# A change to a kernel

A Trainium2 kernel in raw Bass. Each change is traced through the code before it is run; then its result is given, and at the end why.

## The inputs

From the reference program:

~~~python
kernel_name = 'mk_adj_ffn_d1_adj_r2_0c1cb7'
~~~

The reference program's inputs, by name, type and shape:

~~~text
x: float32 [8192, 128]
adj: float32 [8192, 8192]
L0_gnn_W: float32 [128, 128]
L0_ffn_W_fx: float32 [512, 128]
L0_ffn_b_fx: float32 [512]
L0_ffn_W_x: float32 [512, 128]
L0_ffn_b_x: float32 [512]
L0_ffn_W_slice: float32 [64, 64]
L0_ffn_b_slice: float32 [64]
L0_ffn_temperature: float32 [1, 8, 1, 1]
L0_ffn_hy_in_w: float32 [1168, 512]
L0_ffn_hy_conv_w: float32 [640, 3]
L0_ffn_hy_conv_b: float32 [640]
L0_ffn_hy_dt_bias: float32 [8]
L0_ffn_hy_A_log: float32 [8]
L0_ffn_hy_D: float32 [8]
L0_ffn_hy_fcD_w: float32 [8, 512]
L0_ffn_hy_norm_w: float32 [512]
L0_ffn_hy_out_w: float32 [512, 512]
L0_ffn_out_w: float32 [128, 512]
L0_ffn_out_b: float32 [128]
~~~

## The kernel

This version passes the check below. Parts that the changes do not touch are left out, as marked.

~~~python
from collections import namedtuple
from contextlib import ExitStack, contextmanager
import concourse.bass as bass
from concourse import mybir
ALU = mybir.AluOpType
ACT = mybir.ActivationFunctionType
AX = mybir.AxisListType
F32 = mybir.dt.float32
F32R = mybir.dt.float32r
P = 128
D = 128
CH = 512
T4 = CH // P
RING = 4
H = 8
HD = 64
G = 64
HG = H * G
INNER = H * HD
NS = 64
CONV = INNER + 2 * NS
KW = 3
PROJ = 2 * INNER + 2 * NS + 2 * H
LN_EPS = 1e-5
EXP_MAX = 88.0
DECAY_MIN = -1.0e4
Chunk = namedtuple("Chunk", "n m J k last")
Seg = namedtuple("Seg", "rounds chunks")
class Steps:
    def __init__(self, sem, names):
        self.sem, self.names = sem, names.split()
    def value(self, name, rnd=0):
        return rnd * len(self.names) + self.names.index(name) + 1
def wait_step(eng, steps, name, rnd=0):
    eng.wait_ge(steps.sem, steps.value(name, rnd))
@contextmanager
def rounds(eng, count):
    if count == 1:
        yield 0
    else:
        with eng.Fori(0, count) as g:
            yield g
# ... lines 43 to 58 left out
        segs, k = [], 0
# ... lines 60 to 74 left out
def plan_second_reading(blocks, n, m):
    plan = []
    for I in reversed(range(blocks - 1)):
        a, b = divmod(I, RING)
        segs = []
        straight = RING - 1 - b
        if straight:
# ... lines 82 to 94 stand in the diff
    return plan, n, m
def gnn_slice_ffn(nc, x, adj, gnn_W, W_fx, b_fx, W_x, b_x, W_slice, b_slice, temperature, in_w, conv_w,
                  conv_b, dt_bias, A_log, Dp, fcD_w, norm_w, hy_out_w, out_w, out_b, out):
    N = x.shape[0]
    BL = N // CH
    TILES = N // P
    first_plan, n1, m1 = plan_first_reading(BL)
    second_plan, n2, m2 = plan_second_reading(BL, n1, m1)
    contracted_at = {}
    for segs in first_plan:
        for seg in segs:
            for r in range(seg.rounds):
                contracted_at.update((c.n + RING * r, c.m + RING * r) for c in seg.chunks if c.m is not None)
    n_at = {m: n for n, m in contracted_at.items()}
# ... lines 109 to 120 stand in the diff
        def psum(name, shape):
            return ctx.enter_context(nc.psum_tensor(name, shape, F32))
        def sem(name):
            return ctx.enter_context(nc.semaphore(name))
# ... lines 125 to 128 left out
        bank_c = psum("bank_c", [P, CH])
        a_ring = sb("a_ring", [P, RING, T4, CH])
        hi = sb("hi", [P, 4, 2 * CH], F32R)
        lo = sb("lo", [P, 4, 2 * CH], F32R)
        sup = sb("sup", [P, TILES, D])
        rows = sb("rows", [P, BL, CH])
        x1 = rows[:, :, :].rearrange("p b (t d) -> p (b t) d", d=D)
# ... lines 136 to 142 left out
        logit = sb("logit", [P, 2, HG])
        expd = sb("expd", [P, 2, HG])
        sw = sb("sw", [P, 2, HG])
        w_raw = sw
        in_wT = sb("in_wT", [P, INNER // P, PROJ])
# ... lines 148 to 162 left out
        bn = sb("bn", [P, T4, 6])
# ... lines 164 to 182 stand in the diff
        rtemp = sb("rtemp", [P, H])
        bsl = sb("bsl", [P, G])
        out_bc = sb("out_bc", [P, 1])
        sw_dram = nc.dram_tensor("sw_dram", [N, HG], F32, kind="Internal").ap()
        a_in = [sem(f"a_in{i}") for i in range(RING)]
        act_sum = sem("act_sum")
        dve_sum = sem("dve_sum")
        t_done = sem("t_done")
        hi_done = sem("hi_done")
        lo_done = sem("lo_done")
# ... lines 193 to 198 left out
        tiny_in = sem("tiny_in")
# ... lines 200 to 204 left out
        prep_v = Steps(sem("prep_v"), "stats aggr eps rstd norm")
        prep_a = Steps(sem("prep_a"), "sqrt")
# ... lines 207 to 231 stand in the diff
                  for r in range(INNER // P)]
# ... lines 233 to 264 left out
        L = G
        KC = INNER // P
        TTs = tmp(P, HG)
        snorm = tmp(L, H)
        snorm_e = tmp(L, H)
        rsnorm = tmp(L, H)
        b_fx_w = sb("b_fx_w", [L, INNER])
        norm_ww = sb("norm_ww", [L, INNER])
        st_b = tmp(L, H, HD)
        st_s = st_b
        u_tok = tmp(L, INNER)
# ... lines 276 to 282 stand in the diff
        cva = tmp(P, CK, L)
# ... lines 284 to 290 stand in the diff
        Cpad = tmp(NS, L + 2)
        x_tok = tmp(L, INNER)
        dtr = tmp(L, 2, H)
        dta = tmp(L, 2, H)
# ... lines 295 to 297 left out
        dtm = tmp(L, 2, H)
        dt = tmp(L, 2, H)
        dec = tmp(L, 2, H)
        decm = tmp(L, 2, H)
        dt_bw = sb("dt_bw", [L, H])
        a_lw = sb("a_lw", [L, H])
        a_cl = tmp(L, H)
        a_ex = tmp(L, H)
# ... lines 306 to 308 left out
        cb = [tmp(L, L) for _ in range(2)]
        cbh = [tmp(L, H, L) for _ in range(2)]
        dmix = dec_e
        dsum = dec_e[0]
        fcd = tmp(L, H)
        xf = u_tok.rearrange("p (h c) -> p h c", h=H)
        y_s = z_tok
        yg = ygn = ygw = y_s
        ygs = sb("ygs", [L, 1])
        ygm = sb("ygm", [L, 1])
        ygq = sb("ygq", [L, 1])
        ygr = sb("ygr", [L, 1])
        ygT = tmp(P, KC, L)
# ... lines 322 to 333 stand in the diff
        y_done = sem("y_done")
        y_out = [sem(f"y_out{i}") for i in range(2)]
        o_col = logit
        y_row = expd
        def lin(base, step, g):
            return base + step * g
        a_rows = adj.rearrange("(b t p) c -> b p t c", p=P, t=T4)
        x_rows = x.rearrange("(b t p) d -> b p t d", p=P, t=T4)
        sw_rows = sw_dram.rearrange("(b t p) c -> b p t c", p=P, t=T4)
        out_rows = out.rearrange("(b t p) d -> b p t d", p=P, t=T4)
# ... lines 344 to 349 stand in the diff
            (temp[:, :], wide(temperature.rearrange("a h b c -> (a h b c)"), P)),
# ... lines 351 to 363 left out
        TINY_FIRST = 3
        TINY = 16 * (len(tiny) - TINY_FIRST)
        block = ctx.enter_context(nc.Block())
        @block.sync
        def _(sp):
# ... lines 369 to 390 left out
            def load(n, slot, K, J):
                sp.dma_start(a_ring[:, slot], a_rows[K][:, :, bass.ds(J * CH, CH)]).then_inc(a_in[slot], 16)
            for K, segs in enumerate(first_plan):
# ... lines 394 to 398 left out
                for seg in segs:
                    with rounds(sp, seg.rounds) as g:
# ... lines 401 to 408 stand in the diff
                                if c.m is not None:
                                    sp.wait_ge(lo_done, lin(2 * (c.m - RING + 1), 2 * RING, g))
                                else:
                                    sp.wait_ge(act_sum, lin(old + 1, RING, g))
                                    sp.wait_ge(dve_sum, lin(old + 1, RING, g))
                            load(c.n, c.n % RING, K, lin(c.J, RING, g))
            load_x(BL)
            for I, segs in second_plan:
                load_x(2 * BL - 1 - I)
                for seg in segs:
                    with rounds(sp, seg.rounds) as g:
                        for c in seg.chunks:
                            if c.n < N0 + RING:
                                sp.wait_ge(act_sum, c.n - RING + 1)
# ... lines 423 to 447 stand in the diff
                if h == 0:
                    pe.wait_ge(a_in[n % RING], lin(16 * (n // RING + 1), 16, g))
                if m >= 1:
                    pe.wait_ge(lo_done, lin(2 * (m - 1) + h + 1, 2 * RING, g))
                for s in range(2):
                    for t in range(T4):
                        at = s * CH + t * P
                        col = (2 * h + s) * P
                        ins = pe.transpose(turned[h][:, at:at + P], a_ring[:, n % RING, t, col:col + P], ident[:, :])
                ins.then_inc(t_done, 1)
# ... lines 458 to 548 left out
            def slice_step(k, fins, g=0):
                R2 = RING // 2
                if 0 <= k < TILES:
                    pe.wait_ge(xa_done, lin(k + 1, R2, g))
                    wait_step(pe, fin_v, "add", fins - 1)
                    if k >= 1:
                        pe.wait_ge(xtc_done, lin(k, R2, g))
                    pe.transpose(bank_a[:, 0:P], xn_a[:, k % 2, :], ident[:, :]).then_inc(xt_done, 1)
                q = k - 1
                if 0 <= q < TILES:
                    if q >= 1:
                        pe.wait_ge(sm_done.sem, lin(sm_done.value("bias", q - 1), 3 * R2, g))
                    pe.wait_ge(xtc_done, lin(q + 1, R2, g))
                    pe.matmul(bank_c[:, :], xnT[:, q % 2, :], W_logT[:, :], start=True, stop=True).then_inc(lg_done, 1)
                q = k - 5
                if 0 <= q < TILES:
                    pe.wait_ge(sw_done.sem, lin(sw_done.value("weights", q), 2 * R2, g))
                    pe.wait_ge(xb_done, lin(q + 1, R2, g))
                    pe.matmul(bank_b[:, :], xn_b[:, q % 2, :], sw[:, q % 2, :], start=(q == 0), stop=(q == TILES - 1),
                              skip_group_check=True).then_inc(tt_done, 1)
            fins = 0
            for I, segs in second_plan:
                if fins == 0:
# ... lines 572 to 580 stand in the diff
                            last = i == len(segs) - 1 and j == len(seg.chunks) - 1
                            chunk_sums(c, last, None if last and I == 0 else c.n + 1, g)
# ... lines 583 to 594 stand in the diff
            wait_step(pe, sw_done, "total", TILES - 1)
# ... lines 596 to 598 left out
            wait_step(pe, MIX_A, "TT")
# ... lines 600 to 603 left out
            wait_step(pe, MIX_V, "u")
            for c in range(KC):
# ... lines 606 to 614 stand in the diff
                                    uT[:, c, :], start=(c == 0), stop=(c == KC - 1))
# ... lines 616 to 621 left out
            inc(ins)
# ... lines 623 to 628 stand in the diff
                ins = pe.matmul(acc[0:L, i * L:(i + 1) * L], xT[0:NS, KC, :], Cpad[:, at:at + L], start=True, stop=True)
# ... lines 630 to 633 left out
            for i, (w, name) in enumerate(((more, "rhs0"), (less, "rhs1"))):
                wait_step(pe, MIX_V, name)
                inc(pe.matmul(turned[i][0:L, 0:H * L], w[:, :], seg_rhs[i].rearrange("p a b -> p (a b)"),
                              start=True, stop=True))
            wait_step(pe, MIX_V, "dt_add")
# ... lines 639 to 644 stand in the diff
                                start=True, stop=True)
            inc(ins)
            wait_step(pe, MIX_V, "ygw")
# ... lines 648 to 650 left out
            wait_step(pe, MIX_V, "ygTc")
# ... lines 652 to 667 left out
            def last_block(r, n, m, g=0, final=False, start=False):
                for h in range(2):
# ... lines 670 to 672 left out
                        pe.wait_ge(ot_done, lin(r - 1, RING, g))
# ... lines 674 to 681 stand in the diff
            with rounds(pe, BL // RING - 2) as g:
# ... lines 683 to 688 left out
        def _(act):
            def high(m, h, g=0):
                act.wait_ge(t_done, lin(2 * m + h + 1, 2 * RING, g))
                if m >= 2:
                    act.wait_ge(mm_done, lin(2 * (m - 2) + h + 1, 2 * RING, g))
                act.activation(hi[:, 2 * (m % 2) + h, :], turned[h][:, :], ACT.Copy).then_inc(hi_done, 1)
# ... lines 695 to 756 left out
            def slice_step(k, g=0):
                R2 = RING // 2
                if 0 <= k < TILES:
                    act.wait_ge(xt_done, lin(k + 1, R2, g))
                    if k >= 2:
                        act.wait_ge(lg_done, lin(k - 1, R2, g))
# ... lines 763 to 774 stand in the diff
                        for c in seg.chunks:
# ... lines 776 to 779 left out
                                save_sums(BL - 1)
# ... lines 781 to 809 stand in the diff
            inc(act.activation(m_hi[:, :], bank_c[:, :], ACT.Copy))
            def finish_columns(r, g=0):
                act.wait_ge(mm_done, lin(2 * (m2 + r + 1), 2 * RING, g))
                if r >= 2:
                    act.wait_ge(nat_done, lin(r - 1, RING, g))
# ... lines 815 to 822 stand in the diff
                last_block(r, n, m)
# ... lines 824 to 828 left out
        def _(dve):
            def rest(m, h, g=0):
                dve.wait_ge(hi_done, lin(2 * m + h + 1, 2 * RING, g))
                slot = 2 * (m % 2) + h
                dve.tensor_tensor(lo[:, slot, :], turned[h][:, :], hi[:, slot, :], ALU.subtract).then_inc(lo_done, 1)
# ... lines 834 to 905 left out
            def finish(f):
# ... lines 907 to 914 left out
                dve.tensor_tensor(nat[:, :, :], bank_a[:, :].rearrange("p (t d) -> p t d", t=T4),
                                  sup[:, I * T4:(I + 1) * T4, :], ALU.add).then_inc(fin_v.sem, 1)
                wait_step(dve, fin_v, "add", f)
                dve.scalar_tensor_tensor(out=nat[:, :, :], in0=nat[:, :, :], scalar=0.0,
                                         in1=dcol[:, I * T4:(I + 1) * T4].unsqueeze(2).to_broadcast([P, T4, D]),
                                         op0=ALU.max, op1=ALU.mult).then_inc(fin_v.sem, 1)
                wait_step(dve, fin_v, "relu", f)
                i = BL + f
# ... lines 923 to 928 stand in the diff
                if 0 <= q < TILES:
                    lt = logit[:, q % 2, :].rearrange("p (h g) -> p h g", h=H)
                    dve.wait_ge(lg_done, lin(q + 1, R2, g))
                    if q >= 2:
                        dve.wait_ge(exp_done, lin(q - 1, R2, g))
# ... lines 934 to 1020 stand in the diff
                wait_step(dve, MIX_A, name)
            def Tw(name):
                wait_step(dve, MIX_T, name)
            order = iter(MIX_V.names)
            def inc(name, ins):
                assert next(order) == name, name
# ... lines 1027 to 1034 stand in the diff
            inc("snorm_e", dve.tensor_scalar(snorm_e, snorm, 1e-5, None, ALU.add))
            V("snorm_e")
            inc("rsnorm", dve.reciprocal(rsnorm, snorm_e))
            inc("st_b", dve.tensor_tensor(st_b, b_fx_w[:, :].rearrange("p (h c) -> p h c", h=H),
                                          bc(snorm, [L, H, HD]), ALU.mult))
            V("st_b")
            Tw("st")
            inc("st_s", dve.tensor_tensor(st_s, bank_c[0:L, :].rearrange("p (h c) -> p h c", h=H), st_b, ALU.add))
            V("st_s")
# ... lines 1044 to 1053 stand in the diff
            inc("bpad", dve.tensor_copy(cpad[0:NS, KC:, 2:], acc[0:NS, 0:2 * L].rearrange("p (k l) -> p k l", k=2)))
            V("bpad")
            inc("c0", dve.tensor_tensor(cva, cpad[:, :, 0:L], bc(conv_ws[:, :, 0], [P, CK, L]), ALU.mult))
# ... lines 1057 to 1082 stand in the diff
            Aw("dln")
# ... lines 1084 to 1093 stand in the diff
                                                 bc(decm[:, i, :], [L, H, L]), ALU.mult))
            Tw("cb")
            inc("cb0", dve.tensor_tensor(cb[0], acc[0:L, 0:L], less[:, :], ALU.mult))
# ... lines 1097 to 1109 stand in the diff
            V("cbd1")
            for i in range(2):
                Aw(f"dec{i}")
# ... lines 1113 to 1118 stand in the diff
            inc("xf", dve.tensor_tensor(xf, x_tok.rearrange("p (h c) -> p h c", h=H), bc(fcd, [L, H, HD]), ALU.mult))
            V("xf")
# ... lines 1121 to 1123 left out
            inc("yg", dve.tensor_tensor(yg, y_s, gate, ALU.mult))
            V("yg")
            inc("ssq", dve.tensor_tensor_reduce(z_e, yg, yg, 1.0, 0.0, ALU.mult, ALU.add, ygs[:, :]))
            V("ssq")
            inc("mean", dve.tensor_scalar(ygm[:, :], ygs[:, :], 1.0 / INNER, 1e-5, ALU.mult, ALU.add))
# ... lines 1129 to 1132 left out
            V("ygn")
# ... lines 1134 to 1139 stand in the diff
            inc("bd0", dve.tensor_copy(bd[0:HD, :, 0:G], src[0:HD]))
# ... lines 1141 to 1143 left out
            def rows_out(r, g=0):
                dve.wait_ge(nat_done, lin(r + 1, RING, g))
                if r >= 2:
                    dve.wait_ge(y_out[r % 2], lin(16 * (r // 2), 16 * RING // 2, g))
                dve.tensor_tensor(y_row[:, r % 2, :].rearrange("p (t d) -> p t d", t=T4),
# ... lines 1149 to 1156 stand in the diff
                for r, n, m in LAST_BLOCKS[RING:2 * RING]:
# ... lines 1158 to 1163 left out
        def _(pool):
# ... lines 1165 to 1179 left out
            with nc.allow_non_contiguous_dma(reason="a few hundred parameters"):
                for dst, src in tiny[TINY_FIRST:]:
                    pool.dma_start(dst, src).then_inc(tiny_in, 16)
            def support_rest(c, g=0):
                pool.wait_ge(sh_done, lin(c.m + 1, RING, g))
                pool.tensor_tensor(s_lo[:, c.m % 2, :], supf[:, bass.ds(lin(c.J, RING, g) * CH, CH)],
                                   s_hi[:, c.m % 2, :], ALU.subtract).then_inc(sl_done, 1)
            def slice_step(k, g=0):
                R2 = RING // 2
# ... lines 1189 to 1211 stand in the diff
                        with rounds(pool, seg.rounds) as g:
# ... lines 1213 to 1233 stand in the diff
          "L0_ffn_hy_out_w", "L0_ffn_out_w", "L0_ffn_out_b"]
def kernel(**inputs):
# ... lines 1236 to 1240 left out
    for name in INPUTS:
        a = np.ascontiguousarray(inputs[name])
        arrays[f"in_{name}"] = a
        args.append(nc.dram_tensor(f"in_{name}", a.shape, mybir.dt.from_np(a.dtype), kind="ExternalInput").ap())
# ... lines 1245 to 1249 left out
~~~

## The check

Each version is built for the chip and then run in the instruction-level simulator with its race detector on. The run must end, and the outputs must be finite and agree with the reference within bounds. A version can fail by a data race, a semaphore race, a deadlock, NaN or inf, wrong values, a read of memory that it has not written, or a refusal by the build. The simulator fills memory that was never written with NaN and refuses most reads of bytes that still belong to an earlier tile.

## Change 1, to the kernel above

~~~diff
--- before.py
+++ after.py
@@ -82,13 +82,13 @@
             segs.append(Seg(1, [Chunk(n + i, m + i, I + 1 + i, i, False) for i in range(straight)]))
             n, m = n + straight, m + straight
         loops = blocks // RING - 1 - a
-        parts = [loops] if straight else [1, loops - 1]
+        parts = [loops] if straight > 1 or not loops else [1, loops - 1]
         if not I:
             parts = [loops - 1, 1]
         done = 0
         for k in parts:
             if k:
-                segs.append(Seg(k, [Chunk(n + i, m + i, RING * (a + 1 + done) + i, i if not segs else None, False)
+                segs.append(Seg(k, [Chunk(n + i, m + i, RING * (a + 1 + done) + i, straight + RING * done + i if k == 1 else None, False)
                                     for i in range(RING)]))
                 n, m, done = n + RING * k, m + RING * k, done + k
         plan.append((I, segs))
@@ -109,12 +109,14 @@
     n_at[m1] = n1
     assert n1 == BL * BL and n1 % RING == 0 and n2 % RING == 0 and m2 % 2 == 0
     SLICE_LAST = TILES + 4
+    SLICE_ALONE = TILES - 6
+    LATE = SLICE_ALONE - 3
     M0 = m1
     N0 = n1
     def sliced(m_base):
         i = m_base - M0
         k = i // 2
-        return k if i > 0 and i % 2 == 1 and k <= TILES - 7 else None
+        return k if i > 0 and i % 2 == 1 and k < SLICE_ALONE else None
     with ExitStack() as ctx:
         def sb(name, shape, dt=F32):
             return ctx.enter_context(nc.sbuf_tensor(name, shape, dt))
@@ -164,19 +166,15 @@
         mv = sb("mv", [P, T4, 2])
         sd = sb("sd", [P, T4])
         rstd4 = sb("rstd4", [P, T4])
-        stat = sb("stat", [P, 2, 6])
-        both_st = sb("both_st", [P, 2])
-        gap = sb("gap", [P, 1])
-        within = sb("within", [P, 1])
-        vareps = sb("vareps", [P, 2])
-        mean = sb("mean", [P, TILES])
+        mvx = sb("mvx", [P, TILES, 2])
         rstd = sb("rstd", [P, TILES])
         half = sb("half", [P, 1])
         xns = sb("xns", [P, 6, D])
         xn_a, xn_b, xnT = xns[:, 0:2, :], xns[:, 2:4, :], xns[:, 4:6, :]
         junk = xns[:, 0:4, :].rearrange("p a d -> p (a d)").bitcast(mybir.dt.bfloat16)
         mx = sb("mx", [P, H])
-        den = sb("den", [P, H])
+        neg_mx = sb("neg_mx", [P, 2, H])
+        den = sb("den", [P, 2, H])
         rden = sb("rden", [P, 2, H])
         sw_sum = sb("sw_sum", [P, HG])
         temp = sb("temp", [P, H])
@@ -207,25 +205,24 @@
         prep_t = Steps(sem("prep_t"), "support")
         deg_v = Steps(sem("deg_v"), "rows one inv scaled")
         deg_a = Steps(sem("deg_a"), "sqrt")
-        fin_v = Steps(sem("fin_v"), "add relu x1")
+        fin_v = Steps(sem("fin_v"), "add relu x1 stats aggr eps")
         fin_t = Steps(sem("fin_t"), "turned")
         fin_sums = sem("fin_sums")
-        st_done = Steps(sem("st_done"), "stats sum gap mean within half var")
         rstd_done = sem("rstd_done")
         xa_done = sem("xa_done")
         xt_done = sem("xt_done")
         xtc_done = sem("xtc_done")
         lg_done = sem("lg_done")
-        sm_done = Steps(sem("sm_done"), "bias max shift")
+        sm_done = Steps(sem("sm_done"), "bias max neg")
         exp_done = sem("exp_done")
-        rd_done = Steps(sem("rd_done"), "sum inv")
+        rd_done = sem("rd_done")
         xb_done = sem("xb_done")
         sw_done = Steps(sem("sw_done"), "weights total")
         sw_out = [sem(f"sw_out{i}") for i in range(2)]
+        sw_late = [sem(f"sw_late{i}") for i in range(2)]
         tt_done = sem("tt_done")
         set_v = Steps(sem("set_v"), "tmax tinv bx_wide wslT wlog blog_sum blog")
         set_t = Steps(sem("set_t"), "wslT wlog blog")
-        conv_v = sem("conv_v")
         units = [("in", in_w[r * P:min((r + 1) * P, PROJ), :], min(P, PROJ - r * P),
                   in_wT[:, :, r * P:min((r + 1) * P, PROJ)]) for r in range(-(-PROJ // P))]
         units += [("ho", hy_out_w[r * P:(r + 1) * P, :], P, hy_outT[:, :, r * P:(r + 1) * P])
@@ -276,7 +273,7 @@
         uT = tmp(P, KC, L)
         z_tok = tmp(L, INNER)
         z_e = tmp(L, INNER)
-        z_1 = z_r = z_e
+        z_1 = z_e
         gate = tmp(L, INNER)
         CK = KC + 2
         cpad = tmp(P, CK, L + 2)
@@ -284,7 +281,6 @@
         cvb = tmp(P, CK, L)
         cvc = tmp(P, CK, L)
         cve = tmp(P, CK, L)
-        cvr = cve
         xT = tmp(P, CK, L)
         conv_ws = sb("conv_ws", [P, CK, KW])
         conv_bs = sb("conv_bs", [P, CK])
@@ -322,12 +318,12 @@
         bd = lnxT[:, :].rearrange("p (k d) -> p k d", k=KC)
         less = sb("less", [L, L])
         more = sb("more", [L, L])
-        MIX_V = Steps(sem("mix_v"), "snorm snorm_e rsnorm st_b st_s u uTc gpad C0 C1 xpad bpad c0 c1 c2 cb "
-                      "ce1 cr xT Cp dt_add dt_abs dt_one dt_max dt dtm decm "
-                      "rhs0 rhs1 cb0 cb1 xtok zc ze1 zr gate cbd0 cbd1 mix0 mix1 dsum fcd xf y yg ssq mean rms "
+        MIX_V = Steps(sem("mix_v"), "gpad C0 C1 snorm snorm_e rsnorm st_b st_s u uTc xpad bpad c0 c1 c2 c01 c012 cb "
+                      "dt_add dt_neg dt_abs ce1 cr xT Cp dt_one dt_max dt dtm decm "
+                      "rhs0 rhs1 cb0 cb1 xtok cbd0 cbd1 mix0 mix1 dsum zc zr gate fcd xf y yg ssq mean rms "
                       "ygn ygw ygTc bd0 bd1 mlo")
-        MIX_A = Steps(sem("mix_a"), "TT u_z cexp zexp dexp dln aexp dneg dec0 dec1 sqrt mhi")
-        MIX_T = Steps(sem("mix_t"), "snorm st uT z xbc bc dt cb xtok seg0 seg1 fcd y ygT ot M")
+        MIX_A = Steps(sem("mix_a"), "TT aexp cexp dexp dln u_z zexp dec0 dec1 sqrt mhi")
+        MIX_T = Steps(sem("mix_t"), "snorm st uT xbc bc dt z cb xtok seg0 seg1 fcd y ygT ot M")
         MIX_P = Steps(sem("mix_p"), "bdz")
         ot_done = sem("ot_done")
         nat_done = sem("nat_done")
@@ -344,6 +340,7 @@
         LAST_BLOCKS = [(r, n2 + r, m2 + r) for r in range(BL)]
         fin_m = [m1] + [segs[-1].chunks[-1].m + RING * (segs[-1].rounds - 1) + 1 for _, segs in second_plan]
         fin_xt = [sum(1 for m in range(m1, fm) if sliced(m) is not None) for fm in fin_m]
+        fin_xt[-1] += 1
         def wide(vec, parts):
             return vec.partition_broadcast(parts)
         tiny = [
@@ -401,8 +398,8 @@
                         for c in seg.chunks:
                             old = c.n - RING
                             if old in contracted_at:
-                                sp.wait_ge(lo_done, 2 * (contracted_at[old] + 1))
-                            elif old >= 0:
+                                sp.wait_ge(t_done, 2 * (contracted_at[old] + 1))
+                            if old >= 0:
                                 sp.wait_ge(act_sum, old + 1)
                                 sp.wait_ge(dve_sum, old + 1)
                             if seg.rounds > 1:
@@ -423,25 +420,16 @@
                                 sp.wait_ge(dve_sum, c.n - RING + 1)
                             sp.wait_ge(t_done, lin(2 * (c.m - RING + 1), 2 * RING, g))
                             load(c.n, c.n % RING, I, lin(c.J, RING, g))
+            for q in range(LATE, TILES):
+                wait_step(sp, sw_done, "weights", q)
+                sp.dma_start(sw_dram[q * P:(q + 1) * P, :], sw[:, q % 2, :]).then_inc(sw_late[q % 2], 16)
             for i in range(2):
-                sp.wait_ge(sw_out[i], 16 * (TILES // 2))
-            def load_sw(r, n, m, g=0):
-                sp.wait_ge(t_done, lin(2 * (m - RING + 1), 2 * RING, g))
-                sp.dma_start(a_ring[:, n % RING], sw_rows[r + RING * g]).then_inc(a_in[n % RING], 16)
-            def store_y(r, g=0):
-                sp.wait_ge(y_done, lin(r + 1, RING, g))
-                sp.dma_start(out_rows[g * -RING + (BL - 1 - r)], y_row[:, r % 2, :].rearrange("p (t d) -> p t d", t=T4))\
-                    .then_inc(y_out[r % 2], 16)
-            for r, n, m in LAST_BLOCKS[:RING]:
-                load_sw(r, n, m)
-            with rounds(sp, BL // RING - 1) as g:
-                for r, n, m in LAST_BLOCKS[RING:2 * RING]:
-                    store_y(r - RING, g)
-                    load_sw(r, n, m, g)
-            for r in range(BL - RING, BL):
-                store_y(r)
-            for i in range(2):
-                sp.wait_ge(y_out[i], 16 * (BL // 2))
+                sp.wait_ge(sw_out[i], 16 * len(range(i, LATE, 2)))
+                sp.wait_ge(sw_late[i], 16 * (TILES // 2 - len(range(i, LATE, 2))))
+            with rounds(sp, BL // RING) as g:
+                for r, n, m in LAST_BLOCKS[:RING]:
+                    sp.wait_ge(t_done, lin(2 * (m - RING + 1), 2 * RING, g))
+                    sp.dma_start(a_ring[:, n % RING], sw_rows[r + RING * g]).then_inc(a_in[n % RING], 16)
         @block.tensor
         def _(pe):
             def turn(n, m, h, g=0):
@@ -572,9 +560,6 @@
                     pe.wait_ge(row_done, BL)
                 finish(fins)
                 fins += 1
-                if fins == 1:
-                    for k in (-2, -1):
-                        slice_step(k, fins)
                 for i, seg in enumerate(segs):
                     with rounds(pe, seg.rounds) as g:
                         for j, c in enumerate(seg.chunks):
@@ -583,12 +568,11 @@
                             k = sliced(c.m)
                             if k is not None:
                                 slice_step(k, fins, g)
+            slice_step(SLICE_ALONE, fins)
             finish(fins)
             fins += 1
-            for k in range(TILES - 6, SLICE_LAST + 1):
+            for k in range(SLICE_ALONE + 1, SLICE_LAST + 1):
                 slice_step(k, fins)
-            def T_(name, rnd=0):
-                return wait_step(pe, MIX_T, name)
             def inc(ins):
                 ins.then_inc(MIX_T.sem, 1)
             pe.wait_ge(tt_done, TILES)
@@ -606,9 +590,6 @@
                 ins = pe.transpose(bank_b[:, c * L:(c + 1) * L], u_tok[:, c * P:(c + 1) * P], ident[0:L, 0:L])
             inc(ins)
             wait_step(pe, MIX_V, "uTc")
-            for c in range(KC):
-                ins = pe.matmul(bank_c[0:L, :], uT[:, c, :], in_wT[:, c, 0:INNER], start=(c == 0), stop=(c == KC - 1))
-            inc(ins)
             for k in range(KC):
                 for c in range(KC):
                     ins = pe.matmul(bank_b[:, k * L:(k + 1) * L], in_wT[:, c, INNER + k * P:INNER + (k + 1) * P],
@@ -623,6 +604,9 @@
             for c in range(KC):
                 ins = pe.matmul(bank_a[0:L, 0:2 * H], uT[:, c, :], in_wT[:, c, PROJ - 2 * H:PROJ],
                                 start=(c == 0), stop=(c == KC - 1))
+            inc(ins)
+            for c in range(KC):
+                ins = pe.matmul(bank_c[0:L, :], uT[:, c, :], in_wT[:, c, 0:INNER], start=(c == 0), stop=(c == KC - 1))
             inc(ins)
             wait_step(pe, MIX_V, "Cp")
             for i, at in ((0, 0), (1, 2)):
@@ -639,6 +623,9 @@
             for c in range(KC):
                 ins = pe.matmul(bank_a[0:L, 0:H], xT[:, c, :], fcD_T[:, c, :], start=(c == 0), stop=(c == KC - 1))
             inc(ins)
+            wait_step(pe, MIX_A, "dec1")
+            for h in range(2):
+                turn(n2, m2, h)
             wait_step(pe, MIX_V, "dsum")
             for h in range(H):
                 ins = pe.matmul(bank_c[0:L, h * HD:(h + 1) * HD], dsum[:, h, :], x_tok[:, h * HD:(h + 1) * HD],
@@ -674,8 +661,6 @@
                     contract(m, h, True, True, g, m_hi, m_lo, into=(acc, bank_c)[r % 2])
                 if not start:
                     back(r - 1, g)
-            turn(n2, m2, 0)
-            turn(n2, m2, 1)
             wait_step(pe, MIX_V, "mlo")
             for r, n, m in LAST_BLOCKS[:RING]:
                 last_block(r, n, m, start=(r == 0))
@@ -763,12 +748,13 @@
                     act.activation(xnT[:, k % 2, :], bank_a[:, 0:P], ACT.Copy).then_inc(xtc_done, 1)
                 q = k - 2
                 if 0 <= q < TILES:
-                    act.wait_ge(sm_done.sem, lin(sm_done.value("shift", q), 3 * R2, g))
+                    act.wait_ge(sm_done.sem, lin(sm_done.value("neg", q), 3 * R2, g))
                     if q >= 2:
                         act.wait_ge(sw_done.sem, lin(sw_done.value("weights", q - 2), 2 * R2, g))
-                    act.activation(expd[:, q % 2, :], logit[:, q % 2, :], ACT.Exp).then_inc(exp_done, 1)
-            for k in (-2, -1):
-                slice_step(k)
+                    for h in range(H):
+                        ins = act.activation(expd[:, q % 2, h * G:(h + 1) * G], logit[:, q % 2, h * G:(h + 1) * G],
+                                             ACT.Exp, bias=neg_mx[:, q % 2, h:h + 1], accum_out=den[:, q % 2, h:h + 1])
+                    ins.then_inc(exp_done, 1)
             for I, segs in second_plan:
                 for seg in segs:
                     with rounds(act, seg.rounds) as g:
@@ -781,29 +767,29 @@
                             k = sliced(c.m - 1)
                             if k is not None:
                                 slice_step(k, g)
-            for k in range(TILES - 6, SLICE_LAST + 1):
+            for k in range(SLICE_ALONE, SLICE_LAST + 1):
                 slice_step(k)
             def inc(ins):
                 ins.then_inc(MIX_A.sem, 1)
             act.wait_ge(tt_done, TILES)
             inc(act.activation(TTs, bank_b[:, :], ACT.Copy))
-            wait_step(act, MIX_T, "z")
-            inc(act.activation(z_tok, bank_c[0:L, :], ACT.Copy))
+            wait_step(act, MIX_V, "snorm")
+            inc(act.activation(a_ex, a_cl, ACT.Exp))
             wait_step(act, MIX_V, "cb")
             inc(act.activation(cve, cvb, ACT.Exp, scale=-1.0))
-            wait_step(act, MIX_A, "u_z")
-            inc(act.activation(z_e, z_tok, ACT.Exp, scale=-1.0))
             wait_step(act, MIX_V, "dt_abs")
             inc(act.activation(dtc, dtb, ACT.Exp))
             wait_step(act, MIX_V, "dt_one")
             inc(act.activation(dtd, dtm, ACT.Ln))
-            wait_step(act, MIX_V, "snorm")
-            inc(act.activation(a_ex, a_cl, ACT.Exp))
-            wait_step(act, MIX_V, "dtm")
-            inc(act.activation(dec, decm, ACT.Copy, scale=-1.0))
+            wait_step(act, MIX_T, "z")
+            inc(act.activation(z_tok, bank_c[0:L, :], ACT.Copy))
+            wait_step(act, MIX_A, "u_z")
+            inc(act.activation(z_e, z_tok, ACT.Exp, scale=-1.0))
             for i in range(2):
                 wait_step(act, MIX_T, f"seg{i}")
                 inc(act.activation(dec_e[i], turned[i][0:L, 0:H * L].rearrange("p (h l) -> p h l", h=H), ACT.Exp))
+            for h in range(2):
+                high(m2, h)
             wait_step(act, MIX_V, "mean")
             inc(act.activation(ygq[:, :], ygm[:, :], ACT.Sqrt))
             wait_step(act, MIX_T, "M")
@@ -815,8 +801,9 @@
                 act.activation(o_col[:, r % 2, :], (acc, bank_c)[r % 2][:, :], ACT.Identity, bias=out_bc[:, 0:1])\
                     .then_inc(ot_done, 1)
             def last_block(r, n, m, g=0):
-                high(m, 0, g)
-                high(m, 1, g)
+                if r >= 1:
+                    high(m, 0, g)
+                    high(m, 1, g)
                 if r >= 1:
                     finish_columns(r - 1, g)
             for r, n, m in LAST_BLOCKS[:RING]:
@@ -923,6 +910,17 @@
                 dve.wait_ge(x_landed[i % 2], 16 * (i // 2 + 1))
                 dve.tensor_tensor(x1[:, f * T4:(f + 1) * T4, :], nat[:, :, :], x_in[:, i % 2], ALU.add)\
                     .then_inc(fin_v.sem, 1)
+                wait_step(dve, fin_v, "x1", f)
+                for t in range(T4):
+                    ins = dve.bn_stats(bn[:, t, :], x1[:, f * T4 + t, :])
+                ins.then_inc(fin_v.sem, 1)
+                wait_step(dve, fin_v, "stats", f)
+                for t in range(T4):
+                    ins = dve.bn_aggr(mvx[:, f * T4 + t, :], bn[:, t, :])
+                ins.then_inc(fin_v.sem, 1)
+                wait_step(dve, fin_v, "aggr", f)
+                dve.tensor_scalar(mvx[:, f * T4:(f + 1) * T4, 1], mvx[:, f * T4:(f + 1) * T4, 1], LN_EPS, None, ALU.add)\
+                    .then_inc(fin_v.sem, 1)
             def slice_logits(k, g=0):
                 R2 = RING // 2
                 q = k - 1
@@ -934,87 +932,57 @@
                     dve.tensor_tensor(logit[:, q % 2, :], bank_c[:, :], b_log[:, :], ALU.add).then_inc(sm_done.sem, 1)
                     dve.wait_ge(sm_done.sem, lin(sm_done.value("bias", q), 3 * R2, g))
                     if q >= 1:
-                        dve.wait_ge(sm_done.sem, lin(sm_done.value("shift", q - 1), 3 * R2, g))
+                        dve.wait_ge(sm_done.sem, lin(sm_done.value("neg", q - 1), 3 * R2, g))
                     dve.tensor_reduce(mx[:, :], lt, AX.X, ALU.max).then_inc(sm_done.sem, 1)
                     dve.wait_ge(sm_done.sem, lin(sm_done.value("max", q), 3 * R2, g))
-                    dve.tensor_tensor(lt, lt, mx[:, :].unsqueeze(2).to_broadcast([P, H, G]), ALU.subtract)\
-                        .then_inc(sm_done.sem, 1)
-            def slice_rows(k, fins, g=0):
+                    dve.tensor_scalar(neg_mx[:, q % 2, :], mx[:, :], -1.0, None, ALU.mult).then_inc(sm_done.sem, 1)
+            def slice_rows(k, g=0, count=1):
                 R2 = RING // 2
                 q = k + 1
                 if 0 <= q < TILES:
                     ti = lin(q, R2, g)
-                    dve.wait_ge(rstd_done, lin(q + 1, R2, g))
+                    dve.wait_ge(rstd_done, (q + R2 * (count - 1)) // T4 + 1)
                     if q >= 2:
                         dve.wait_ge(xt_done, lin(q - 1, R2, g))
                     dve.tensor_scalar(xn_a[:, q % 2, :], x1[:, bass.ds(ti, 1), :].rearrange("p a d -> p (a d)"),
-                                      mean[:, bass.ds(ti, 1)], rstd[:, bass.ds(ti, 1)],
+                                      mvx[:, bass.ds(ti, 1), 0], rstd[:, bass.ds(ti, 1)],
                                       ALU.subtract, ALU.mult).then_inc(xa_done, 1)
                 q = k - 3
                 if 0 <= q < TILES:
+                    ti = lin(q, R2, g)
                     dve.wait_ge(exp_done, lin(q + 1, R2, g))
-                    if q >= 1:
-                        dve.wait_ge(rd_done.sem, lin(rd_done.value("inv", q - 1), 2 * R2, g))
-                    dve.tensor_reduce(den[:, :], expd[:, q % 2, :].rearrange("p (h g) -> p h g", h=H), AX.X, ALU.add)\
-                        .then_inc(rd_done.sem, 1)
-                    dve.wait_ge(rd_done.sem, lin(rd_done.value("sum", q), 2 * R2, g))
                     if q >= 2:
                         dve.wait_ge(sw_done.sem, lin(sw_done.value("weights", q - 2), 2 * R2, g))
-                    dve.reciprocal(rden[:, q % 2, :], den[:, :]).then_inc(rd_done.sem, 1)
+                    dve.reciprocal(rden[:, q % 2, :], den[:, q % 2, :]).then_inc(rd_done, 1)
                     if q >= 2:
                         dve.wait_ge(tt_done, lin(q - 1, R2, g))
-                    ti = lin(q, R2, g)
                     dve.tensor_scalar(xn_b[:, q % 2, :], x1[:, bass.ds(ti, 1), :].rearrange("p a d -> p (a d)"),
-                                      mean[:, bass.ds(ti, 1)], rstd[:, bass.ds(ti, 1)],
+                                      mvx[:, bass.ds(ti, 1), 0], rstd[:, bass.ds(ti, 1)],
                                       ALU.subtract, ALU.mult).then_inc(xb_done, 1)
-                q = k + 2
-                if 0 <= q < TILES:
-                    ti = lin(q, R2, g)
-                    wait_step(dve, fin_v, "x1", fins - 1)
-                    dve.bn_stats(stat[:, q % 2, :], x1[:, bass.ds(ti, 1), :].rearrange("p a d -> p (a d)"))\
-                        .then_inc(st_done.sem, 1)
-                    even, odd = stat[:, q % 2, 1:3], stat[:, q % 2, 4:6]
-                    def after(name):
-                        dve.wait_ge(st_done.sem, lin(st_done.value(name, q), 7 * R2, g))
-                    after("stats")
-                    dve.tensor_tensor(both_st[:, :], even, odd, ALU.add).then_inc(st_done.sem, 1)
-                    dve.tensor_tensor(gap[:, :], even[:, 0:1], odd[:, 0:1], ALU.subtract).then_inc(st_done.sem, 1)
-                    after("sum")
-                    dve.tensor_scalar(mean[:, bass.ds(ti, 1)], both_st[:, 0:1], 0.5, None, ALU.mult)\
-                        .then_inc(st_done.sem, 1)
-                    dve.tensor_scalar(within[:, :], both_st[:, 1:2], 1.0 / D, LN_EPS, ALU.mult, ALU.add)\
-                        .then_inc(st_done.sem, 1)
-                    after("gap")
-                    dve.tensor_scalar(gap[:, :], gap[:, :], 0.5, None, ALU.mult).then_inc(st_done.sem, 1)
-                    if q >= 2:
-                        dve.wait_ge(rstd_done, lin(q - 1, R2, g))
-                    after("half")
-                    dve.tensor_scalar(vareps[:, q % 2:q % 2 + 1], gap[:, :], gap[:, 0:1], within[:, 0:1],
-                                      ALU.mult, ALU.add).then_inc(st_done.sem, 1)
             fins = 0
             for I, segs in second_plan:
-                for i, seg in enumerate(segs):
+                for seg in segs:
                     with rounds(dve, seg.rounds) as g:
-                        for j, c in enumerate(seg.chunks):
+                        for c in seg.chunks:
                             rest(c.m, 0, g)
                             rest(c.m, 1, g)
                             k = sliced(c.m - 1)
                             if k is not None:
                                 slice_logits(k, g)
-                            if i == 0 and j == 0:
+                            if c.k == 0:
                                 finish(fins)
                                 fins += 1
-                                if fins == 1:
-                                    for k in (-2, -1):
-                                        slice_rows(k, fins)
+                                if fins == 2:
+                                    slice_rows(-1)
                             k = sliced(c.m - 2)
                             if k is not None:
-                                slice_rows(k, fins, g)
+                                slice_rows(k, g, seg.rounds)
+            slice_logits(SLICE_ALONE)
+            slice_rows(SLICE_ALONE)
             finish(fins)
-            fins += 1
-            for k in range(TILES - 6, SLICE_LAST + 1):
+            for k in range(SLICE_ALONE + 1, SLICE_LAST + 1):
                 slice_logits(k)
-                slice_rows(k, fins)
+                slice_rows(k)
             def V(name):
                 wait_step(dve, MIX_V, name)
             def Aw(name):
@@ -1027,8 +995,11 @@
                 ins.then_inc(MIX_V.sem, 1)
             def bc(ap, shape):
                 return ap.unsqueeze(2).to_broadcast(shape)
+            inc("gpad", dve.memset(cpad, 0.0))
+            inc("C0", dve.memset(Cpad, 0.0))
+            inc("C1", dve.memset(ygs[:, :], 0.0))
+            dve.wait_ge(tiny_in, TINY)
             Tw("snorm")
-            dve.wait_ge(tiny_in, TINY)
             dve.tensor_scalar(a_cl, a_lw[:, :], EXP_MAX, None, ALU.min)
             inc("snorm", dve.tensor_copy(snorm, bank_a[0:L, 0:H]))
             V("snorm")
@@ -1044,10 +1015,6 @@
             inc("u", dve.tensor_tensor(u_tok.rearrange("p (h c) -> p h c", h=H), st_s, bc(rsnorm, [L, H, HD]), ALU.mult))
             Tw("uT")
             inc("uTc", dve.tensor_copy(uT, bank_b[:, 0:KC * L].rearrange("p (k l) -> p k l", k=KC)))
-            inc("gpad", dve.memset(cpad, 0.0))
-            inc("C0", dve.memset(Cpad, 0.0))
-            inc("C1", dve.memset(ygs[:, :], 0.0))
-            V("gpad")
             Tw("xbc")
             inc("xpad", dve.tensor_copy(cpad[:, 0:KC, 2:], bank_b[:, 0:KC * L].rearrange("p (k l) -> p k l", k=KC)))
             Tw("bc")
@@ -1057,26 +1024,26 @@
             inc("c1", dve.tensor_tensor(cvb, cpad[:, :, 1:L + 1], bc(conv_ws[:, :, 1], [P, CK, L]), ALU.mult))
             inc("c2", dve.tensor_tensor(cvc, cpad[:, :, 2:L + 2], bc(conv_ws[:, :, 2], [P, CK, L]), ALU.mult))
             V("c2")
-            dve.tensor_tensor(cva, cva, cvb, ALU.add).then_inc(conv_v, 1)
-            dve.wait_ge(conv_v, 1)
-            dve.tensor_tensor(cva, cva, cvc, ALU.add).then_inc(conv_v, 1)
-            dve.wait_ge(conv_v, 2)
+            inc("c01", dve.tensor_tensor(cva, cva, cvb, ALU.add))
+            V("c01")
+            inc("c012", dve.tensor_tensor(cva, cva, cvc, ALU.add))
+            V("c012")
             inc("cb", dve.tensor_tensor(cvb, cva, bc(conv_bs[:, :], [P, CK, L]), ALU.add))
-            Aw("cexp")
-            inc("ce1", dve.tensor_scalar(cve, cve, 1.0, None, ALU.add))
-            V("ce1")
-            inc("cr", dve.reciprocal(cvr, cve))
-            V("cr")
-            inc("xT", dve.tensor_tensor(xT, cvb, cvr, ALU.mult))
-            V("xT")
-            inc("Cp", dve.tensor_copy(Cpad[:, 1:L + 1], xT[0:NS, KC + 1, :]))
             Tw("dt")
             inc("dt_add", dve.tensor_tensor(dtr, bank_a[0:L, 0:2 * H].rearrange("p (a h) -> p a h", a=2),
                                             dt_bw[:, :].unsqueeze(1).to_broadcast([L, 2, H]), ALU.add))
             V("dt_add")
-            dve.tensor_scalar(dta, dtr, -1.0, None, ALU.mult).then_inc(conv_v, 1)
-            dve.wait_ge(conv_v, 3)
+            inc("dt_neg", dve.tensor_scalar(dta, dtr, -1.0, None, ALU.mult))
+            V("dt_neg")
             inc("dt_abs", dve.tensor_tensor(dtb, dtr, dta, ALU.min))
+            Aw("cexp")
+            inc("ce1", dve.tensor_scalar(cve, cve, 1.0, None, ALU.add))
+            V("ce1")
+            inc("cr", dve.reciprocal(cve, cve))
+            V("cr")
+            inc("xT", dve.tensor_tensor(xT, cvb, cve, ALU.mult))
+            V("xT")
+            inc("Cp", dve.tensor_copy(Cpad[:, 1:L + 1], xT[0:NS, KC + 1, :]))
             Aw("dexp")
             inc("dt_one", dve.tensor_scalar(dtm, dtc, 1.0, None, ALU.add))
             inc("dt_max", dve.tensor_scalar(dtr, dtr, 0.0, None, ALU.max))
@@ -1084,10 +1051,9 @@
             V("dt_max")
             inc("dt", dve.tensor_tensor(dt, dtr, dtd, ALU.add))
             V("dt")
-            Aw("aexp")
-            inc("dtm", dve.tensor_tensor(decm, dt, a_ex.unsqueeze(1).to_broadcast([L, 2, H]), ALU.mult))
-            Aw("dneg")
-            inc("decm", dve.tensor_scalar(decm, dec, DECAY_MIN, None, ALU.max))
+            inc("dtm", dve.tensor_tensor(dec, dt, a_ex.unsqueeze(1).to_broadcast([L, 2, H]), ALU.mult))
+            V("dtm")
+            inc("decm", dve.tensor_scalar(decm, dec, -1.0, DECAY_MIN, ALU.mult, ALU.max))
             V("decm")
             for i, w in enumerate((less, more)):
                 inc(f"rhs{i}", dve.tensor_tensor(seg_rhs[i], w[:, :].unsqueeze(1).to_broadcast([L, H, L]),
@@ -1097,13 +1063,7 @@
             inc("cb1", dve.tensor_tensor(cb[1], acc[0:L, L:2 * L], more[:, :], ALU.mult))
             Tw("xtok")
             inc("xtok", dve.tensor_copy(x_tok, bank_b[0:L, :]))
-            Aw("zexp")
-            inc("zc", dve.tensor_scalar(z_1, z_e, 1.0, None, ALU.add))
-            V("zc")
-            inc("ze1", dve.reciprocal(z_r, z_1))
-            V("ze1")
-            inc("zr", dve.tensor_tensor(gate, z_tok, z_r, ALU.mult))
-            inc("gate", dve.memset(ygm[:, :], 0.0))
+            V("cb1")
             for i in range(2):
                 inc(f"cbd{i}", dve.tensor_tensor(cbh[i], cb[i].unsqueeze(1).to_broadcast([L, H, L]),
                                                  bc(dt[:, i, :], [L, H, L]), ALU.mult))
@@ -1113,6 +1073,11 @@
                 inc(f"mix{i}", dve.tensor_tensor(dmix[i], dec_e[i], cbh[i], ALU.mult))
             V("mix1")
             inc("dsum", dve.tensor_tensor(dsum, dmix[0], dmix[1], ALU.add))
+            inc("zc", dve.tensor_scalar(z_1, z_e, 1.0, None, ALU.add))
+            V("zc")
+            inc("zr", dve.reciprocal(z_1, z_1))
+            V("zr")
+            inc("gate", dve.tensor_tensor(gate, z_tok, z_1, ALU.mult))
             Tw("fcd")
             inc("fcd", dve.tensor_tensor(fcd, bank_a[0:L, 0:H], Dw[:, :], ALU.add))
             V("fcd")
@@ -1134,6 +1099,8 @@
             inc("ygw", dve.tensor_tensor(ygw, ygn, norm_ww[:, :], ALU.mult))
             Tw("ygT")
             inc("ygTc", dve.tensor_copy(ygT, bank_b[:, 0:KC * L].rearrange("p (k l) -> p k l", k=KC)))
+            rest(m2, 0)
+            rest(m2, 1)
             Tw("ot")
             wait_step(dve, MIX_P, "bdz")
             src = bank_a[:, 0:KC * L].rearrange("p (k l) -> p k l", k=KC)
@@ -1149,8 +1116,9 @@
                                   bank_a[:, :].rearrange("p (t d) -> p t d", t=T4),
                                   x1[:, bass.ds(lin(r * T4, RING * T4, g), T4), :], ALU.add).then_inc(y_done, 1)
             for r, n, m in LAST_BLOCKS[:RING]:
-                rest(m, 0)
-                rest(m, 1)
+                if r >= 1:
+                    rest(m, 0)
+                    rest(m, 1)
                 if r >= 2:
                     rows_out(r - 2)
             with rounds(dve, BL // RING - 1) as g:
@@ -1189,23 +1157,27 @@
                 q = k - 3
                 if 0 <= q < TILES:
                     s3 = sw[:, q % 2, :].rearrange("p (h g) -> p h g", h=H)
-                    pool.wait_ge(rd_done.sem, lin(rd_done.value("inv", q), 2 * R2, g))
+                    pool.wait_ge(rd_done, lin(q + 1, R2, g))
                     if q >= 2:
                         pool.wait_ge(tt_done, lin(q - 1, R2, g))
-                        pool.wait_ge(sw_out[q % 2], lin(16 * (q // 2), 16, g))
+                        if q - 2 < LATE:
+                            pool.wait_ge(sw_out[q % 2], lin(16 * (q // 2), 16, g))
+                        else:
+                            pool.wait_ge(sw_late[q % 2], 16 * len(range(q - 2, LATE - 1, -2)))
                     pool.tensor_tensor(s3, expd[:, q % 2, :].rearrange("p (h g) -> p h g", h=H),
                                        rden[:, q % 2, :].unsqueeze(2).to_broadcast([P, H, G]), ALU.mult)\
                         .then_inc(sw_done.sem, 1)
-                    pool.wait_ge(sw_done.sem, lin(sw_done.value("weights", q), 2 * R2, g))
-                    pool.dma_start(sw_dram[bass.ds(lin(q * P, R2 * P, g), P), :], sw[:, q % 2, :])\
-                        .then_inc(sw_out[q % 2], 16)
+                    if k < SLICE_ALONE:
+                        pool.wait_ge(sw_done.sem, lin(sw_done.value("weights", q), 2 * R2, g))
+                        pool.dma_start(sw_dram[bass.ds(lin(q * P, R2 * P, g), P), :], sw[:, q % 2, :])\
+                            .then_inc(sw_out[q % 2], 16)
+                    else:
+                        wait_step(pool, sw_done, "weights", q)
                     pool.tensor_tensor(sw_sum[:, :], sw_sum[:, :], sw[:, q % 2, :], ALU.add).then_inc(sw_done.sem, 1)
-                q = k + 2
-                if 0 <= q < TILES:
-                    ti = lin(q, R2, g)
-                    pool.wait_ge(st_done.sem, lin(st_done.value("var", q), 7 * R2, g))
-                    pool.tensor_tensor(rstd[:, bass.ds(ti, 1)], vareps[:, q % 2:q % 2 + 1], half[:, :], ALU.pow)\
-                        .then_inc(rstd_done, 1)
+            def roots(f):
+                wait_step(pool, fin_v, "eps", f)
+                pool.tensor_tensor(rstd[:, f * T4:(f + 1) * T4], mvx[:, f * T4:(f + 1) * T4, 1],
+                                   half[:, :].to_broadcast([P, T4]), ALU.pow).then_inc(rstd_done, 1)
             for segs in first_plan:
                 for seg in segs:
                     if any(c.m is not None for c in seg.chunks):
@@ -1213,21 +1185,30 @@
                             for c in seg.chunks:
                                 if c.m is not None:
                                     support_rest(c, g)
-            for I, segs in second_plan:
+            for f, (I, segs) in enumerate(second_plan):
                 for seg in segs:
                     with rounds(pool, seg.rounds) as g:
                         for c in seg.chunks:
                             support_rest(c, g)
-                            if c.m == M0:
-                                for k in (-2, -1):
-                                    slice_step(k)
+                            if c.k == (1 if f else 0):
+                                roots(f)
                             k = sliced(c.m - 3)
                             if k is not None:
                                 slice_step(k, g)
-            for k in range(TILES - 6, SLICE_LAST + 1):
+            slice_step(SLICE_ALONE)
+            roots(BL - 1)
+            for k in range(SLICE_ALONE + 1, SLICE_LAST + 1):
                 slice_step(k)
-            pool.wait_ge(fin_v.sem, fin_v.value("x1", BL - 1))
             pool.memset(bd, 0.0).then_inc(MIX_P.sem, 1)
+            def store_y(r, g=0):
+                pool.wait_ge(y_done, lin(r + 1, RING, g))
+                pool.dma_start(out_rows[g * -RING + (BL - 1 - r)], y_row[:, r % 2, :].rearrange("p (t d) -> p t d", t=T4))\
+                    .then_inc(y_out[r % 2], 16)
+            with rounds(pool, BL // RING) as g:
+                for r in range(RING):
+                    store_y(r, g)
+            for i in range(2):
+                pool.wait_ge(y_out[i], 16 * (BL // 2))
 INPUTS = ["x", "adj", "L0_gnn_W", "L0_ffn_W_fx", "L0_ffn_b_fx", "L0_ffn_W_x", "L0_ffn_b_x", "L0_ffn_W_slice",
           "L0_ffn_b_slice", "L0_ffn_temperature", "L0_ffn_hy_in_w", "L0_ffn_hy_conv_w", "L0_ffn_hy_conv_b",
           "L0_ffn_hy_dt_bias", "L0_ffn_hy_A_log", "L0_ffn_hy_D", "L0_ffn_hy_fcD_w", "L0_ffn_hy_norm_w",
~~~

### Trace

1. The diff in order.
- Plan: `parts` splits differently for one straight chunk; `k` is numbered in every single-round segment.
- Constants: `SLICE_ALONE`, `LATE`.
- Buffers: `mvx`, `neg_mx` and a two-slot `den` replace `stat`, `mean` and others.
- Semaphores: `fin_v` grows to 6 steps, `st_done` and `conv_v` go, `rd_done` becomes plain, `sw_late` is new.
- `MIX_V`, `MIX_A`, `MIX_T` are reordered, and `fin_xt[-1]` gains 1.
- SP: first-reading waits change, late `sw` stores are added, output stores leave.
- PE: `z` moves after `dt`, the turn of `m2` moves up, one slice step precedes the last finish.
- ACT: exp takes bias and `accum_out`; `high(m2)` moves up.
- DVE: statistics move into `finish`, memsets move up, the gate moves down.
- Pool: `roots(f)`, late stores skipped, `store_y` added.

2. Size. `k < TILES - 6` needs chunk index i = 2k+1 to exist. BL=16 fits: TILES=64, SLICE_ALONE=58, 120 second-reading chunks, last sliced i=115. BL=8 gives 28 chunks against 51 wanted, so 16 is used below. Block f then holds f+1 chunks, starting at i=f(f+1)/2.

3. Does every block have the markers? I=14: straight=1, loops=0, parts `[0]`, so only k=0; Pool uses `c.k == (1 if f else 0)`, which covers f=0. I=13 has straight k=0,1. I=11: parts `[1,0]` gives k=0..3. I=10: straight k=0, then `[1,0]` gives k=1..4. I=0: `[2,1]`, with k=0,1,2 straight. Each marker occurs once, outside a loop.

4. `rstd_done`. DVE waits `(q + R2 * (count - 1)) // T4 + 1`, fixed for a whole loop. First trip: at i=1, `finish(1)` makes fins=2 and `slice_rows(-1)` takes q=0, waiting for 1. Pool ran `roots(0)` at i=0 after `eps` 0, which DVE issued at i=0. Middle: f=13 loops three rounds, with last q=51, block 12, already rooted. Last loop: f=14, i=108..115, last q=57, wait 15; `roots(14)` sits at i=106. After the loops, `slice_rows(58)` takes q=59, wait 15; `slice_rows(59)` takes q=60, wait 16, after `finish(15)` and Pool's `roots(BL - 1)`. No cycle appears.

5. Could the last finish block? PE runs `slice_step(58)` before it. It needs `xa_done` 59, given by DVE's `slice_rows(57)` at i=117. Then finish needs 59 `xtc_done` by the `+= 1`. ACT's `slice_step(SLICE_ALONE)` follows its chunk loop and supplies the 59th. For q=53 PE needs weights 53, made by Pool's `slice_step(56)` at i=116, and `xb_done` 54, made by DVE at i=115. Closed.

6. Statistics. `bn` is rewritten in `finish(f+1)` only after the wait for `aggr` f. The in-place epsilon add follows `aggr`; `roots` waits on `eps`. The mean column is ready before `slice_rows` because its `rstd_done` wait implies `eps`. `bn_aggr` writes mean and variance, the two columns used. `half[:, :].to_broadcast([P, T4])` is a zero-step SBUF operand of four elements, matching the output.

7. Softmax slots. DVE writes `neg_mx[q%2]` after exp q-2, since `exp_done` must be q-1. ACT waits for `neg` q, then writes eight 64-column pieces and eight `den` columns, incrementing on the last. The Trainium skill's ScalarE page describes the affine input and the accumulator along the free dimension, which gives exp(x-max) and its sum. Is `den[q%2]` reused early? ACT waits for weights q-2; Pool issues these only after `rd_done`, hence after the reciprocal of q-2. `mx` is guarded by `neg` q-1. Closed.

8. `sw` stores. Pool stores q=0..54 (`k < 58`): 28 even, 27 odd, equal to `len(range(i, 55, 2))`. SP stores 55..63: 4 even, 5 odd, matching `TILES // 2` minus those. Reuse: q=55 waits `sw_out[1]` 432 = 16·27; q=56 waits `sw_out[0]` 448 = 16·28; q=57 waits `sw_late[1]` 16; q=58 waits `sw_late[0]` 16; q=63 waits for 4 stores. One store per semaphore is in flight, so the skill's DMA warning about two DMAs sharing a semaphore does not bite. SP reaches them after its adjacency loads, and for these stores it waits on Pool only through `weights`.

9. SP's first reading. A contracted slot now waits for its transposes (`t_done`) plus both sums, instead of `lo_done`. The transposes and sums are the readers of `a_ring`. The second reading already needs the sums of every chunk, so they are produced. Their exact place on the engines is left out.

10. Mix order. The `inc` names run gpad, C0, C1, snorm through uTc, xpad, bpad, c0, c1, c2, c01, c012, cb, dt_add, dt_neg, dt_abs, ce1 through Cp, dt_one through decm, rhs, cb0, cb1, xtok, cbd, mix, dsum, zc, zr, gate: the new list. The removed `V("gpad")` is covered by `V("snorm")`, a higher count of the same semaphore. `Aw("dneg")` is replaced by `V("dtm")`, and -1·x then max is done in one instruction. `Aw("aexp")` is covered by `Aw("dln")`, later on ACT. `Aw("zexp")` is covered by `dec1`, also later. `V("cb1")` covers both products that `cbd` reads.

11. PE and ACT cycle? PE goes xbc, bc, dt, z, then waits for `Cp`. ACT needs cb, dt_abs, dt_one, then z. DVE needs cexp for Cp and dln for dt; none waits on a later step. `bank_c` is free for z after `st_s` (PE waited `uTc`), and `y` overwrites it only after `dsum`, which follows ACT's `u_z` read through `dec1`.

12. Early turn. `turned` holds seg0 and seg1 until ACT reads them; PE waits `MIX_A` `dec1` first. The slot's `a_in` comes from SP after all `sw` stores, which need no mix step. ACT's `high(m2)` follows `dec1`; DVE's `rest(m2)` follows `ygTc`. Both skip r=0 later, so counts stay whole. Could `hi` or `lo`, now written early, share bytes with a `tmp` buffer? The body of `tmp` is left out, as is the home of the early-memset `cpad`; nothing printed shows an overlap.

13. Output. `store_y` on Pool waits `y_done` r+1+4g and posts `y_out[r%2]`; DVE waits for 16·(r//2) before reusing `y_row`. Final value 128 = 16·8 per semaphore. The `bd` memset loses the `x1` wait, but `roots(BL - 1)` waited on the later `eps` of the same finish.

14. SBUF growth: `mvx` 512 bytes against 328 removed, plus `neg_mx` 64 and `den` 32, about 280 bytes; the total cannot be formed.

15. Weighing: no printed line shows a fault. The riskiest new access is the early transpose into `turned`, closed by `wait_step(pe, MIX_A, "dec1")`. The remaining doubt is the hidden placement of the `tmp` buffers against the earlier `high`, `rest` and memsets. The forecast is a pass.

Verdict before the run: it passes the check (chance of passing: 77 in 100).

### Result

The version passed the check.

## Why change 1 passed

A near version failed with a data race:

~~~text
RaceCondition: Single-core race (core 0)
READ(sup) without proper synchronization with prior op WRITE(sup) which is DVE instruction #1689, but this READ is only synchronized with DVE instructions through #1686.
Prior Instruction I-20222 : DVE TensorTensor wait:S[mix_t]>=8 out=[dt.float32@sup_set+7942:[[8192, 64], [1, 64]]] in=[dt.float32@acc_set:[[512, 64], [1, 64]], dt.float32@less_set:[[64, 64], [1, 64]]] op=AluOpType.mult  update:S[mix_v]++1
[cut]
~~~

From that version to this one:

~~~diff
--- before.py
+++ after.py
@@ -1064,4 +1064,5 @@
             Tw("xtok")
             inc("xtok", dve.tensor_copy(x_tok, bank_b[0:L, :]))
+            V("cb1")
             for i in range(2):
                 inc(f"cbd{i}", dve.tensor_tensor(cbh[i], cb[i].unsqueeze(1).to_broadcast([L, H, L]),
~~~

The weak place is the move of the `zc`, `zr`, `gate` block. Before the change, `V("zc")` and `V("ze1")` stood between `cb0`/`cb1` and the `cbd` products. Both are later counts of `mix_v`, so they also proved the masked products finished. The change carries the block below `dsum`, and its waits go with it; `V("cb1")` restores the ordering before `cbd` reads `cb[i]`.

The near version differs only by that line. The blamed write waits for `S[mix_t]>=8`, which is `cb` in the new `MIX_T`, reads `acc` and `less`, and is therefore `cb0`. Counting the printed DVE instructions `decm`, `rhs0`, `rhs1`, `cb0` fits #1686 to #1689: the last wait on `mix_v` before `cbd0` in the near version is `V("decm")`. The reader is cut; the first printed instruction that reads `cb[0]` is `cbd0`, and the added wait stands right before it. The message names `sup`, so `cb[0]` lies in those bytes.

The deciding rule comes from the message, and the Trainium skill agrees: issue order on the Vector engine does not make a read after a write safe without a wait. It also reports that one intervening operation removed the measured staleness. Here `cb1` and `xtok` intervene, so stale data on a chip is not shown (not run).

The trace in hindsight. The forecast was right. Step 10 decided it: "`V("cb1")` covers both products that `cbd` reads" is the line whose absence failed. Step 15 ranked the early transpose as riskiest instead; no run tests that ranking.

Step 2 has one false count: "28 chunks against 51 wanted". Last k is 25, so i=51, which needs 52 chunks; BL=8 is still excluded. The message's row of 8192 elements in `sup` confirms TILES=64 and BL=16.

The recounted plan, `rstd_done`, store and byte figures hold. Step 9 is too wide where it says that `t_done` and both sums replace `lo_done`: in a segment of several rounds the printed `sp.wait_ge(lo_done, ...)` for a contracted chunk stays, and the sum waits there do not grow with the round. Step 9 rested on the unseen place of the sums, and step 12 on the unseen body of `tmp`; the pass settles both for the simulator only.

To carry over. When a block of Vector instructions is moved later, list the waits that move with it, and check whether a later count of the same semaphore had also been ordering earlier results for the instructions that now come next.
